# Attention max-row loads moved from the SP queue to the ScalarE queue, with the SP stack-load gating adjusted

A Trainium2 kernel in raw Bass, reviewed for correctness before it was run.

## The reference

~~~python
import numpy as np
import jax
import jax.numpy as jnp
def _softmax(x, axis=-1):
    return jax.nn.softmax(x, axis=axis)
def _gelu(x):
    return jax.nn.gelu(x, approximate=True)
def _silu(x):
    return jax.nn.silu(x)
def _sigmoid(x):
    return jax.nn.sigmoid(x)
def _layernorm(x, axis=-1, eps=1e-05):
    m = jnp.mean(x, axis=axis, keepdims=True)
    v = jnp.var(x, axis=axis, keepdims=True)
    return (x - m) / jnp.sqrt(v + eps)
def _scatter_add(tgt, idx, src, axis=0):
    return tgt.at[idx].add(src)
def _segment_sum(src, seg, n):
    return jax.ops.segment_sum(src, seg, n)
kernel_name = 'mk_xattn_ffn_d2_seqx_r8_52f7ee'
def setup_inputs(seed: int=0):
    np.random.seed(seed)
    _w = jnp.asarray
    def _rec_inputs():
        import jax
        import jax.numpy as jnp
        _rk = jax.random.key(seed)
        x = -0.0002928 + 1 * jax.random.normal(jax.random.fold_in(_rk, 1), (8, 256, 128), jnp.float32)
        _lenS = 256 - jax.random.randint(jax.random.fold_in(_rk, 7), (8,), 0, max(1, 256 // 4) + 1, jnp.int32)
        _lenS2 = 256 - jax.random.randint(jax.random.fold_in(_rk, 8), (8,), 0, max(1, 256 // 4) + 1, jnp.int32)
        _ctx_1024P = jax.random.normal(jax.random.fold_in(_rk, 11), (8, 16, 128), jnp.float32)
        _ctx_1024c = jax.random.dirichlet(jax.random.fold_in(_rk, 511), 0.3 * jnp.ones((16,), jnp.float32), (8, 256))
        _ctx_1024t = jnp.einsum('bsk,bkd->bsd', _ctx_1024c, _ctx_1024P)
        _ctx_1024t = _ctx_1024t * jax.lax.rsqrt(jnp.mean(jnp.square(_ctx_1024t)) + 1e-12) * 0.953939
        ctx_1024 = -1.39393e-06 + 0.999914 * (_ctx_1024t + 0.3 * jax.random.normal(jax.random.fold_in(_rk, 611), (8, 256, 128), jnp.float32))
        _validS = jnp.arange(256)[None, :] < _lenS[:, None]
        _validS2 = jnp.arange(256)[None, :] < _lenS2[:, None]
        _causal = jnp.tril(jnp.ones((256, 256), dtype=bool))
        mask_Bx1xSxS2_ik1 = jnp.where(jnp.broadcast_to(_validS2[:, None, None, :], (8, 1, 256, 256)), 1, 0).astype(jnp.int32)
        return (x, ctx_1024, mask_Bx1xSxS2_ik1)
    x, ctx_1024, mask_Bx1xSxS2_ik1 = _rec_inputs()
    def _L0_xattn_setup():
        import jax, jax.numpy as jnp
        import numpy as np
        D_MODEL = 128
        HEADS = 16
        HEAD_DIM = D_MODEL // HEADS
        key = jax.random.key(seed)
        ks = jax.random.split(key, 11)
        B, S = (2, 256)
        scale = 1.0 / np.sqrt(D_MODEL)
        inp = {'Q': jax.random.normal(ks[0], (B, S, D_MODEL), jnp.float32), 'K': jax.random.normal(ks[1], (B, S, D_MODEL), jnp.float32), 'V': jax.random.normal(ks[2], (B, S, D_MODEL), jnp.float32), 'Wq': jax.random.normal(ks[3], (D_MODEL, D_MODEL), jnp.float32) * scale, 'bq': jnp.zeros((D_MODEL,), jnp.float32), 'Wk': jax.random.normal(ks[4], (D_MODEL, D_MODEL), jnp.float32) * scale, 'bk': jnp.zeros((D_MODEL,), jnp.float32), 'Wv': jax.random.normal(ks[5], (D_MODEL, D_MODEL), jnp.float32) * scale, 'bv': jnp.zeros((D_MODEL,), jnp.float32), 'Wo': jax.random.normal(ks[6], (D_MODEL, D_MODEL), jnp.float32) * scale, 'bo': jnp.zeros((D_MODEL,), jnp.float32)}
        return inp
    _L0_xattn_all = _L0_xattn_setup()
    _L0_xattn_in = {k: v for k, v in _L0_xattn_all.items() if k in ('Wq', 'bq', 'Wk', 'bk', 'Wv', 'bv', 'Wo', 'bo')}
    del _L0_xattn_all
    def _L0_ffn_setup():
        import jax, jax.numpy as jnp
        import numpy as np
        B, S, D_MODEL, D_HIDDEN = (4, 256, 128, 512)
        def act_quant(x):
            scale = 127.0 / jnp.clip(jnp.max(jnp.abs(x), axis=-1, keepdims=True), 1e-05)
            return jnp.clip(jnp.round(x * scale), -128, 127) / scale
        def weight_quant(w):
            scale = 1.0 / jnp.clip(jnp.mean(jnp.abs(w)), 1e-05)
            return jnp.clip(jnp.round(w * scale), -1, 1) / scale
        def bit_linear(x, w):
            xq = x + jax.lax.stop_gradient(act_quant(x) - x)
            wq = w + jax.lax.stop_gradient(weight_quant(w) - w)
            return jnp.einsum('bsd,hd->bsh', xq, wq)
        def depthwise_conv1d(x_bcl, w, b):
            y = jax.lax.conv_general_dilated(x_bcl, w, window_strides=(1,), padding=[(1, 1)], dimension_numbers=('NCH', 'OIH', 'NCH'), feature_group_count=x_bcl.shape[1])
            return y + b[None, :, None]
        key = jax.random.key(seed)
        ks = jax.random.split(key, 5)
        lim1 = 1.0 / np.sqrt(D_MODEL)
        lim2 = 1.0 / np.sqrt(D_HIDDEN)
        limc = 1.0 / np.sqrt(3.0)
        return {'x': jax.random.normal(ks[0], (B, S, D_MODEL), dtype=jnp.float32), 'w1': jax.random.uniform(ks[1], (D_HIDDEN, D_MODEL), jnp.float32, -lim1, lim1), 'conv_w': jax.random.uniform(ks[2], (D_HIDDEN, 1, 3), jnp.float32, -limc, limc), 'conv_b': jax.random.uniform(ks[3], (D_HIDDEN,), jnp.float32, -limc, limc), 'w2': jax.random.uniform(ks[4], (D_MODEL, D_HIDDEN), jnp.float32, -lim2, lim2)}
    _L0_ffn_all = _L0_ffn_setup()
    _L0_ffn_in = {k: v for k, v in _L0_ffn_all.items() if k in ('w1', 'conv_w', 'conv_b', 'w2')}
    del _L0_ffn_all
    def _L1_xattn_setup():
        import jax, jax.numpy as jnp
        import numpy as np
        NUM_HEADS = 16
        D_MODEL = 128
        DEPTH = D_MODEL // NUM_HEADS
        def _split_heads(x):
            B, S, _ = x.shape
            return x.reshape(B, S, NUM_HEADS, DEPTH).transpose(0, 2, 1, 3)
        key = jax.random.key(seed)
        ks = jax.random.split(key, 12)
        B, S = (4, 256)
        q = jax.random.normal(ks[0], (B, S, D_MODEL), dtype=jnp.float32)
        k = jax.random.normal(ks[1], (B, S, D_MODEL), dtype=jnp.float32)
        v = jax.random.normal(ks[2], (B, S, D_MODEL), dtype=jnp.float32)
        mask = jax.random.randint(ks[3], (B, 1, S, S), 0, 2, dtype=jnp.int32)
        sc = 1.0 / np.sqrt(D_MODEL)
        Wq = jax.random.normal(ks[4], (D_MODEL, D_MODEL), dtype=jnp.float32) * sc
        Wk = jax.random.normal(ks[5], (D_MODEL, D_MODEL), dtype=jnp.float32) * sc
        Wv = jax.random.normal(ks[6], (D_MODEL, D_MODEL), dtype=jnp.float32) * sc
        Wo = jax.random.normal(ks[7], (D_MODEL, D_MODEL), dtype=jnp.float32) * sc
        bq = jnp.zeros((D_MODEL,), jnp.float32)
        bk = jnp.zeros((D_MODEL,), jnp.float32)
        bv = jnp.zeros((D_MODEL,), jnp.float32)
        bo = jnp.zeros((D_MODEL,), jnp.float32)
        return {'query': q, 'key': k, 'value': v, 'mask': mask, 'Wq': Wq, 'bq': bq, 'Wk': Wk, 'bk': bk, 'Wv': Wv, 'bv': bv, 'Wo': Wo, 'bo': bo}
    _L1_xattn_all = _L1_xattn_setup()
    _L1_xattn_in = {k: v for k, v in _L1_xattn_all.items() if k in ('Wq', 'bq', 'Wk', 'bk', 'Wv', 'bv', 'Wo', 'bo')}
    del _L1_xattn_all
    def _L1_ffn_setup():
        import jax, jax.numpy as jnp
        import numpy as np
        H = 128
        EH = 512
        E = 8
        TOP_K = 2
        EPS = 1e-09
        key = jax.random.key(seed)
        k1, k2, k3, k4 = jax.random.split(key, 4)
        s_h = 1.0 / np.sqrt(H)
        s_eh = 1.0 / np.sqrt(EH)
        return {'hidden_states': jax.random.normal(k1, (4, 256, H), dtype=jnp.float32), 'router_w': jax.random.uniform(k2, (E, H), jnp.float32, -s_h, s_h), 'fc1_w': jax.random.uniform(k3, (E, EH, H), jnp.float32, -s_h, s_h), 'fc2_w': jax.random.uniform(k4, (E, H, EH), jnp.float32, -s_eh, s_eh)}
    _L1_ffn_all = _L1_ffn_setup()
    _L1_ffn_in = {k: v for k, v in _L1_ffn_all.items() if k in ('router_w', 'fc1_w', 'fc2_w')}
    del _L1_ffn_all
    return {'x': x, 'ctx_1024': ctx_1024, 'mask_Bx1xSxS2_ik1': mask_Bx1xSxS2_ik1, 'L0_xattn_Wq': _L0_xattn_in['Wq'], 'L0_xattn_bq': _L0_xattn_in['bq'], 'L0_xattn_Wk': _L0_xattn_in['Wk'], 'L0_xattn_bk': _L0_xattn_in['bk'], 'L0_xattn_Wv': _L0_xattn_in['Wv'], 'L0_xattn_bv': _L0_xattn_in['bv'], 'L0_xattn_Wo': _L0_xattn_in['Wo'], 'L0_xattn_bo': _L0_xattn_in['bo'], 'L0_ffn_w1': _L0_ffn_in['w1'], 'L0_ffn_conv_w': _L0_ffn_in['conv_w'], 'L0_ffn_conv_b': _L0_ffn_in['conv_b'], 'L0_ffn_w2': _L0_ffn_in['w2'], 'L1_xattn_Wq': _L1_xattn_in['Wq'], 'L1_xattn_bq': _L1_xattn_in['bq'], 'L1_xattn_Wk': _L1_xattn_in['Wk'], 'L1_xattn_bk': _L1_xattn_in['bk'], 'L1_xattn_Wv': _L1_xattn_in['Wv'], 'L1_xattn_bv': _L1_xattn_in['bv'], 'L1_xattn_Wo': _L1_xattn_in['Wo'], 'L1_xattn_bo': _L1_xattn_in['bo'], 'L1_ffn_router_w': _L1_ffn_in['router_w'], 'L1_ffn_fc1_w': _L1_ffn_in['fc1_w'], 'L1_ffn_fc2_w': _L1_ffn_in['fc2_w']}
def reference(x, ctx_1024, mask_Bx1xSxS2_ik1, L0_xattn_Wq, L0_xattn_bq, L0_xattn_Wk, L0_xattn_bk, L0_xattn_Wv, L0_xattn_bv, L0_xattn_Wo, L0_xattn_bo, L0_ffn_w1, L0_ffn_conv_w, L0_ffn_conv_b, L0_ffn_w2, L1_xattn_Wq, L1_xattn_bq, L1_xattn_Wk, L1_xattn_bk, L1_xattn_Wv, L1_xattn_bv, L1_xattn_Wo, L1_xattn_bo, L1_ffn_router_w, L1_ffn_fc1_w, L1_ffn_fc2_w):
    import jax
    import jax.numpy as jnp
    def _L0_xattn_ref(Q, K, V, Wq, bq, Wk, bk, Wv, bv, Wo, bo):
        import jax, jax.numpy as jnp
        import numpy as np
        D_MODEL = 128
        HEADS = 16
        HEAD_DIM = D_MODEL // HEADS
        B, S, _ = Q.shape
        def proj(x, W, b):
            y = x @ W.T + b
            return y.reshape(B, S, HEADS, HEAD_DIM).transpose(0, 2, 1, 3)
        q = proj(Q, Wq, bq)
        k = proj(K, Wk, bk)
        v = proj(V, Wv, bv)
        scores = jnp.einsum('bhqd,bhkd->bhqk', q, k) / jnp.sqrt(jnp.asarray(HEAD_DIM, q.dtype))
        weights = jax.nn.softmax(scores, axis=-1)
        ctx = jnp.einsum('bhqk,bhkd->bhqd', weights, v)
        concat = ctx.transpose(0, 2, 1, 3).reshape(B, S, D_MODEL)
        return concat @ Wo.T + bo
    def _L0_ffn_ref(x, w1, conv_w, conv_b, w2):
        import jax, jax.numpy as jnp
        import numpy as np
        B, S, D_MODEL, D_HIDDEN = (4, 256, 128, 512)
        def act_quant(x):
            scale = 127.0 / jnp.clip(jnp.max(jnp.abs(x), axis=-1, keepdims=True), 1e-05)
            return jnp.clip(jnp.round(x * scale), -128, 127) / scale
        def weight_quant(w):
            scale = 1.0 / jnp.clip(jnp.mean(jnp.abs(w)), 1e-05)
            return jnp.clip(jnp.round(w * scale), -1, 1) / scale
        def bit_linear(x, w):
            xq = x + jax.lax.stop_gradient(act_quant(x) - x)
            wq = w + jax.lax.stop_gradient(weight_quant(w) - w)
            return jnp.einsum('bsd,hd->bsh', xq, wq)
        def depthwise_conv1d(x_bcl, w, b):
            y = jax.lax.conv_general_dilated(x_bcl, w, window_strides=(1,), padding=[(1, 1)], dimension_numbers=('NCH', 'OIH', 'NCH'), feature_group_count=x_bcl.shape[1])
            return y + b[None, :, None]
        h = bit_linear(x, w1)
        h = depthwise_conv1d(h.transpose(0, 2, 1), conv_w, conv_b)
        h = h.transpose(0, 2, 1)
        h = jax.nn.silu(h)
        return bit_linear(h, w2)
    def _L1_xattn_ref(query, key, value, mask, Wq, bq, Wk, bk, Wv, bv, Wo, bo):
        import jax, jax.numpy as jnp
        import numpy as np
        NUM_HEADS = 16
        D_MODEL = 128
        DEPTH = D_MODEL // NUM_HEADS
        def _split_heads(x):
            B, S, _ = x.shape
            return x.reshape(B, S, NUM_HEADS, DEPTH).transpose(0, 2, 1, 3)
        B, Sq, _ = query.shape
        q = _split_heads(query @ Wq + bq)
        k = _split_heads(key @ Wk + bk)
        v = _split_heads(value @ Wv + bv)
        scale = 1.0 / jnp.sqrt(jnp.asarray(DEPTH, q.dtype))
        logits = jnp.einsum('bhqd,bhkd->bhqk', q, k) * scale
        logits = logits + mask.astype(logits.dtype) * -1000000000.0
        attn = jax.nn.softmax(logits, axis=-1)
        out = jnp.einsum('bhqk,bhkd->bhqd', attn, v)
        out = out.transpose(0, 2, 1, 3).reshape(B, Sq, D_MODEL)
        return out @ Wo + bo
    def _L1_ffn_ref(hidden_states, router_w, fc1_w, fc2_w):
        import jax, jax.numpy as jnp
        import numpy as np
        H = 128
        EH = 512
        E = 8
        TOP_K = 2
        EPS = 1e-09
        orig_shape = hidden_states.shape
        flat = hidden_states.reshape(-1, H)
        gate_logits = flat @ router_w.T
        gate_probs = jax.nn.softmax(gate_logits, axis=-1)
        topk_w, topk_idx = jax.lax.top_k(gate_probs, TOP_K)
        topk_w = topk_w / jnp.maximum(topk_w.sum(-1, keepdims=True), EPS)
        w_te = jnp.einsum('tke,tk->te', jax.nn.one_hot(topk_idx, E, dtype=topk_w.dtype), topk_w)
        out = jnp.zeros_like(flat)
        for e in range(E):
            h = jax.nn.silu(flat @ fc1_w[e].T)
            y = h @ fc2_w[e].T
            out = out + w_te[:, e:e + 1] * y
        return out.reshape(orig_shape)
    x = x + _L0_xattn_ref(_layernorm(x, axis=-1), ctx_1024, ctx_1024, L0_xattn_Wq, L0_xattn_bq, L0_xattn_Wk, L0_xattn_bk, L0_xattn_Wv, L0_xattn_bv, L0_xattn_Wo, L0_xattn_bo)
    x = x + _L0_ffn_ref(_layernorm(x, axis=-1), L0_ffn_w1, L0_ffn_conv_w, L0_ffn_conv_b, L0_ffn_w2)
    x = x + _L1_xattn_ref(_layernorm(x, axis=-1), ctx_1024, ctx_1024, mask_Bx1xSxS2_ik1, L1_xattn_Wq, L1_xattn_bq, L1_xattn_Wk, L1_xattn_bk, L1_xattn_Wv, L1_xattn_bv, L1_xattn_Wo, L1_xattn_bo)
    x = x + _L1_ffn_ref(_layernorm(x, axis=-1), L1_ffn_router_w, L1_ffn_fc1_w, L1_ffn_fc2_w)
    return x
_drawn_inputs = setup_inputs
def setup_inputs(seed=0):
    import zlib
    import numpy as np
    out = dict(_drawn_inputs(seed))
    spreads = {'L0_xattn_bq': (0.0, 0.372),
     'L0_xattn_bk': (0.0, 0.8),
     'L0_xattn_bv': (0.0, 0.1),
     'L0_xattn_bo': (0.0, 0.1),
     'L1_xattn_bq': (0.0, 0.294),
     'L1_xattn_bk': (0.0, 0.8),
     'L1_xattn_bv': (0.0, 0.1),
     'L1_xattn_bo': (0.0, 0.1)}
    factors = {}
    for name, (base, spread) in spreads.items():
        noise = np.random.default_rng([zlib.crc32(name.encode()), seed]).standard_normal(out[name].shape)
        drawn = base * np.exp(spread * noise) if base else spread * noise
        out[name] = jnp.asarray(drawn.astype(out[name].dtype))
    for name, factor in factors.items():
        out[name] = (out[name] * factor).astype(out[name].dtype)
    return out
~~~

## The kernel before

This version passed the check below.

Parts that the change does not touch are left out, as marked.

~~~python
import numpy as np
import concourse.bass as bass
from concourse import mybir
from contextlib import ExitStack
F32 = mybir.dt.float32
F32R = mybir.dt.float32r
BF16 = mybir.dt.bfloat16
I32 = mybir.dt.int32
U32 = mybir.dt.uint32
ALU = mybir.AluOpType
ACT = mybir.ActivationFunctionType
AX = mybir.AxisListType
P = 128
DMA = 16
LN_EPS = 1e-5
QUANT_EPS = 1e-5
ROUND = 1.5 * 2.0 ** 23
MASK_A, MASK_B = 625.0 * 512.0, 3125.0
assert MASK_A * MASK_B == 1e9
STEPS = {
    "pv": (5, 5),
    "router": (None, 1),
# ... lines 23 to 49 left out
AT = [{stage: steps[layer] for stage, steps in STEPS.items()} for layer in range(2)]
def build(nc, inp, out):
    NB, S, D = inp["x"].shape
    NT = S // P
    H = 16
    DH = D // H
    SETS, HPS = 4, 4
    HR = P // HPS
    FF = inp["L0_ffn_w1"].shape[0]
    FC = FF // P
    E, EH, _ = inp["L1_ffn_fc1_w"].shape
    EC = EH // P
    GT = 4
    NTT = NB * NT
    NG = NTT // GT
    NTOK = NTT * P
    EARLY_B = NB - 3
    PACK, PACKS = 4, 4
    RING = PACK * PACKS
    EARLY = (EARLY_B * S * 2 // P - (E - 1)) // PACK * PACK
    TILES = NTOK * 2 // P + E - 1
    LATE = TILES - EARLY
    ROW = D + 2
    WR = 3
    SLOTS = ((E - 1) * NTT + TILES + RING - 1) // RING * RING * P
    QSCALE = float(1.0 / np.sqrt(np.float32(DH)))
    assert D == P and DH * H == D and SETS * HPS == H
    with ExitStack() as ctx:
        def sb(name, shape, dt=F32):
            return ctx.enter_context(nc.sbuf_tensor(name, shape, dt))
        def sem(name):
            return ctx.enter_context(nc.semaphore(name))
        ps = ctx.enter_context(nc.psum_tensor("ps", [P, 8, 512], F32))
        BANKS_S = (0, 1)
        BANKS_T = (2, 3, 4)
        BANK_O = (5, 6)
        BANK_M = 7
        BANK_W = (0, 1)
        BANK_X = (2, 3, 4)
        BANKS_E = ((2, 3), (5, 6))
        BANK_XT = 2
        BANK_Y = (3, 4)
# ... lines 92 to 121 left out
        EW = 2 * EC * P
# ... lines 123 to 126 left out
        DA = DH + 1
# ... lines 128 to 166 left out
        NR = E + TILES
# ... lines 168 to 199 left out
        q_dram = [nc.dram_tensor(f"q_dram{r}", (H, HR, S), F32).ap() for r in range(2)]
        k_dram = [nc.dram_tensor(f"k_dram{r}", (H, 3 * DH, S), F32).ap() for r in range(2)]
        slots_dram = nc.dram_tensor("slots_dram", (SLOTS, ROW), F32).ap()
        y_dram = nc.dram_tensor("y_dram", (2 * NTOK, D), F32).ap()
# ... lines 204 to 231 left out
        class Att:
            def __init__(self, n):
# ... lines 234 to 240 left out
                self.m_hi, self.m_split = s("m_hi"), s("m_split")
                self.mT_ps, self.mT_sb = s("mT_ps"), s("mT_sb")
                self.m_in = [s("m_in_half0"), s("m_in_half1")]
                self.t_ps, self.p_sb = s("t_ps"), s("p_sb")
# ... lines 245 to 334 left out
            hold(eng, s.st, b * 2 + 2)
            eng.tensor_scalar(ln_ve[:, 0:NT], ln_mv[:, 0:NT, 1], LN_EPS, None, ALU.add).then_inc(s.rstd, 1)
            eng.wait_ge(s.rstd, b * 2 + 1)
            eng.tensor_tensor(ln_rstd[:, 0:NT], ln_ve[:, 0:NT], minus_half[:, 0:NT], ALU.pow).then_inc(s.rstd, 1)
        def ln_apply(eng, s, b, add_bias=None):
            eng.wait_ge(s.rstd, b * 2 + 2)
            eng.wait_ge(s.xT, b)
            for i in range(NT):
                last = eng.tensor_scalar(xn[:, i, :], x_tile(b, i), ln_mv[:, i, 0:1], ln_rstd[:, i:i + 1],
                                         ALU.subtract, ALU.mult)
            last.then_inc(s.xn, 1)
            if add_bias is not None:
                eng.wait_ge(s.xn, b + 1)
                eng.tensor_tensor(x_tiles(b), x_tiles(b),
                                  add_bias[:, None, :].to_broadcast([P, NT, D]), ALU.add).then_inc(s.q, 1)
        def quant_factors(eng, s, b):
            eng.wait_ge(s.xn, b + 1)
            eng.tensor_reduce(qa[:, :, 0], xn[:, :, :], AX.X, ALU.max, apply_absolute_value=True).then_inc(s.q, 1)
            eng.wait_ge(s.q, b * 6 + 1)
            eng.tensor_scalar(qa[:, :, 1], qa[:, :, 0], QUANT_EPS, 1.0 / 127.0, ALU.max, ALU.mult).then_inc(s.q, 1)
            eng.wait_ge(s.q, b * 6 + 2)
            eng.reciprocal(qa[:, :, 2], qa[:, :, 1]).then_inc(s.q, 1)
        def quantise_rows(eng, s, b):
            hold(eng, s.q, b * 6 + 3)
            for i in range(NT):
                last = eng.tensor_scalar(xn[:, i, :], xn[:, i, :], qa[:, i, 2:3], ROUND, ALU.mult, ALU.add)
            last.then_inc(s.q, 1)
            hold(eng, s.q, b * 6 + 4)
            eng.tensor_scalar(xn[:, :, :], xn[:, :, :], ROUND + 127.0, ROUND - 128.0, ALU.min, ALU.max).then_inc(s.q, 1)
            hold(eng, s.q, b * 6 + 5)
            for i in range(NT):
                last = eng.tensor_scalar(xn[:, i, :], xn[:, i, :], ROUND, qa[:, i, 1:2], ALU.subtract, ALU.mult)
            last.then_inc(s.q, 1)
        def xn_transposes(eng, s, b, bank, col, ready):
            eng.wait_ge(*ready)
            for i in range(NT):
                last = eng.transpose(ps[:, bank, col + i * P:col + (i + 1) * P], xn[:, i, :], ident[:, :])
            last.then_inc(s.xT, 1)
        def stack_loads(eng, a, b, r, half):
            sets = slice(2 * half, 2 * half + 2)
            q_src = q_dram[r].rearrange("(s j) w q -> (j w) s q", j=HPS)
            eng.dma_start(q_stack[r][:, sets, :].bitcast(F32), q_src[:, sets, :]).then_inc(a.stack[half], DMA)
            for j in range(HPS):
                k_src = k_dram[r].rearrange("(s j) w q -> j w s q", j=HPS)[j]
                eng.dma_start(k_blocks[r][j * HR + DH:(j + 1) * HR, sets, j, :].bitcast(F32),
                              k_src[:, sets, :]).then_inc(a.stack[half], DMA)
        def max_loads(eng, a, b, r, half):
            eng.wait_ge(a.mT_sb, b * 2 + half + 1)
            for part in range(2):
                eng.dma_start(q_stack[r][part:part + (HPS - 1) * HR + 1:HR, 2 * half:2 * half + 2, :].bitcast(F32),
                              maxT[part * HPS:(part + 1) * HPS, half, :, :]).then_inc(a.m_in[half], DMA)
        def context_load(eng, a, b):
            eng.dma_start(ctx_in[:, :, :], inp["ctx_1024"][bass.ds(b, 1)].rearrange("o (i p) d -> p (o i) d", p=P)
                          ).then_inc(a.ctx_in, DMA)
        def mask_load(eng, a, b):
            m_src = inp["mask_Bx1xSxS2_ik1"][bass.ds(b, 1)]
            eng.dma_start(mask_in[:, :, :], m_src.rearrange("o u (i p) k -> p (o u i) k", p=P)).then_inc(a.k_in, DMA)
        def expert_load(eng, e):
            eng.dma_start(fc_raw[e % 4][:, 0, :].rearrange("p (c d) -> p c d", c=EC),
                          inp["L1_ffn_fc1_w"][e].rearrange("(c p) d -> p c d", p=P)).then_inc(fc_loaded[e % 4], DMA)
            eng.dma_start(fc_raw[e % 4][:, 1, :], inp["L1_ffn_fc2_w"][e]).then_inc(fc_loaded[e % 4], DMA)
        def in_packs(s):
            return len([j for j in range(TILES) if j // PACK % PACKS == s])
        def pack_landed(j):
            g = j // PACK
            return landed[g % PACKS], (g // PACKS * PACK + min(PACK, TILES - g * PACK)) * DMA
        def table_values(eng, part, row):
            n = (EARLY, LATE)[part]
            top = ((E - 1) * EW, SLOTS - P)[row]
            _, values = nc.values_load_multi_w_load_instructions(
                t_tab[part][0:1, row, 0:n], engines=[eng.engine], min_val=0, max_val=top,
                skip_runtime_bounds_check_because="sums of counts that add up to two for each token")
            return values
        def attention_sync(eng, l, part, between={}):
            a = att[l]
            def body(b, r):
                if exists(b + 2) and (l == 1 or after(b, -2)):
                    if after(b, -2):
                        eng.wait_ge(a.cT_ps, b + 2)
                    else:
                        eng.wait_ge(att[0].cT_ps, NB)
                    context_load(eng, a, b + 2)
                    if l == 1:
                        if after(b, -2):
                            eng.wait_ge(a.k_q, b + 2)
                        mask_load(eng, a, b + 2)
                if exists(b + 1):
                    if exists(b - 1):
                        eng.wait_ge(a.t_ps, b * 16)
                    stack_loads(eng, a, b + 1, 1 - r, 1)
                if exists(b):
                    max_loads(eng, a, b, r, 1)
                if exists(b + 2):
                    eng.wait_ge(a.qk_lo, b + 3)
                    if after(b, -1):
                        for half in range(2):
                            eng.wait_ge(a.stack[half], (b + 1) * 5 * DMA)
                    elif l == 1:
                        for half in range(2):
                            eng.wait_ge(att[0].stack[half], NB * 5 * DMA)
                    eng.dma_start(q_dram[r][:, DH:HR, :].rearrange("h w q -> h (w q)"),
                                  qk_parts[:, 0:3, :].bitcast(F32).rearrange("p t q -> p (t q)")).then_inc(a.to_dram, DMA)
                    eng.dma_start(k_dram[r][:, :, :].rearrange("h w q -> h (w q)"),
                                  qk_parts[:, 3:6, :].bitcast(F32).rearrange("p t q -> p (t q)")).then_inc(a.to_dram, DMA)
                    hold(eng, a.to_dram, (b + 3) * 2 * DMA)
                    if exists(b):
                        eng.wait_ge(a.t_ps, b * 16 + 8)
                    else:
                        if l == 0:
                            eng.wait_ge(stack_zeroed, r + 1)
                            eng.wait_ge(zero_stored, 2 * DMA)
                        else:
                            eng.wait_ge(att[0].t_ps, NB * 16)
                    stack_loads(eng, a, b + 2, r, 0)
                if exists(b + 1):
                    max_loads(eng, a, b + 1, 1 - r, 0)
            bodies(eng, body, part, between)
        @block.sync
        def _(eng):
            x_src = inp["x"].rearrange("b (i p) d -> p (b i) d", p=P)
            def x_load(half):
                t = slice(half * NB * NT // 2, (half + 1) * NB * NT // 2)
                eng.dma_start(x_res[:, t, :], x_src[:, t, :]).then_inc(x_loaded[half], DMA)
            x_load(0)
            for n, w in enumerate("qkvo"):
                eng.dma_start(w_raw[:, n, :], inp[f"L0_xattn_W{w}"]).then_inc(w_loaded, DMA)
            context_load(eng, att[0], 0)
            x_load(1)
            for l in range(2):
                eng.dma_start(bq[l][:, :], inp[f"L{l}_xattn_bq"].rearrange("(p o) -> p o", o=1)).then_inc(bias_loaded, DMA)
                eng.dma_start(bk[l][:, :], inp[f"L{l}_xattn_bk"].rearrange("(p o) -> p o", o=1)).then_inc(bias_loaded, DMA)
                eng.dma_start(bv[l][:, :], inp[f"L{l}_xattn_bv"].rearrange("(p o) -> p o", o=1)).then_inc(bias_loaded, DMA)
                eng.dma_start(bo[l][:, :], inp[f"L{l}_xattn_bo"].partition_broadcast(P)).then_inc(bias_loaded, DMA)
            eng.wait_ge(const_ready, 2)
            for r in range(2):
                eng.dma_start(q_dram[r][:, 0:DH, :], zeros[:, :]).then_inc(zero_stored, DMA)
            for n, dst in enumerate((w_raw[:, 4, :], wk[1][:, :], wv[1][:, :], wo[1][:, :])):
                eng.dma_start(dst, inp[f"L1_xattn_W{'qkvo'[n]}"]).then_inc(w1_loaded, DMA)
            eng.dma_start(ffn_raw[:, 0, :, :], inp["L0_ffn_w1"].rearrange("(c p) d -> p c d", p=P)).then_inc(ffn_loaded, DMA)
            eng.dma_start(ffn_raw[:, 1, :, :], inp["L0_ffn_w2"].rearrange("d (c p) -> d c p", p=P)).then_inc(ffn_loaded, DMA)
            eng.dma_start(conv_w[:, :, :], inp["L0_ffn_conv_w"].rearrange("(c p) o k -> p (c o) k", p=P)).then_inc(ffn_loaded, DMA)
            eng.dma_start(conv_b[:, :], inp["L0_ffn_conv_b"].rearrange("(c p) -> p c", p=P),
                          allow_slow_non_contiguous=True).then_inc(ffn_loaded, DMA)
            eng.dma_start(router_raw[:, :], inp["L1_ffn_router_w"]).then_inc(ffn_loaded, DMA)
            attention_sync(eng, 0, "main 0")
            eng.wait_ge(consts, 1)
            eng.dma_start(slots_dram.rearrange("(p t r) w -> p t (r w)", p=P, r=RING),
                          x_ring[:, None, :, :].rearrange("p o r w -> p o (r w)").to_broadcast(
                              [P, SLOTS // P // RING, RING * ROW])).then_inc(zero_stored, DMA)
            eng.wait_ge(wT_ps, 6)
            eng.wait_ge(wT_sb, 2)
            for e in range(4):
                expert_load(eng, e)
            attention_sync(eng, 1, "head")
            attention_sync(eng, 1, "main 1")
            def rows_load(j, first):
                g = j // PACK
                if g >= PACKS and j % PACK == 0:
                    eng.wait_ge(y_out[g % PACKS], g // PACKS * PACK * DMA)
                eng.dma_start(x_ring[:, j % RING, :], slots_dram[bass.ds(first, P), :]).then_inc(landed[g % PACKS], DMA)
            a = att[1]
            eng.wait_ge(t_ready, 1)
            firsts = table_values(eng, 0, 1)
            eng.wait_ge(a.scattered, EARLY_B * 2 * NT * DMA)
            for j in range(EARLY):
                rows_load(j, firsts[j])
            eng.wait_ge(t_ready, 2)
            firsts = table_values(eng, 1, 1)
            eng.wait_ge(a.scattered, NB * 2 * NT * DMA)
            for j in range(EARLY, TILES):
                rows_load(j, firsts[j - EARLY])
            for s in range(PACKS):
                eng.wait_ge(y_out[s], in_packs(s) * DMA)
            y_src = y_dram.rearrange("(k p n) d -> p k (n d)", k=2, p=P)
            for g in range(NG):
                eng.dma_start(y_back[:, g, :, :], y_src[:, :, g * GT * D:(g + 1) * GT * D]).then_inc(landed[g], DMA)
            dst = out.rearrange("b (i p) d -> p (b i) d", p=P)
            for g in range(NG):
                eng.wait_ge(y_added, 2 * g + 2)
                eng.dma_start(dst[:, g * GT:(g + 1) * GT, :], x_res[:, g * GT:(g + 1) * GT, :]).then_inc(out_stored, DMA)
            eng.wait_ge(out_stored, NG * DMA)
        def route_members(eng, t, r):
            a = att[1]
            eng.wait_ge(a.r_top, 3 * t + 3)
            eng.tensor_tensor(r_gap[:, :], r_top[:, :, 0], r_top[:, :, 1], ALU.subtract).then_inc(a.r_gap, 1)
            if after(t, 0):
                eng.wait_ge(a.rank_ps, t)
            eng.tensor_tensor(r_member[r][:, :, :], r_pick[:, 0, :, :], r_pick[:, 1, :, :], ALU.add).then_inc(a.r_member, 1)
            eng.tensor_copy(r_before[r][:, 0, :], r_before[1 - r][:, NT, :])
            eng.wait_ge(a.r_member, t * 3 + 1)
            eng.tensor_tensor(r_before[r][:, 1, :], r_before[1 - r][:, NT, :], r_member[r][:, 0, :], ALU.add
                              ).then_inc(a.r_member, 1)
            eng.wait_ge(a.r_member, t * 3 + 2)
            eng.tensor_tensor(r_before[r][:, 2, :], r_before[r][:, 1, :], r_member[r][:, 1, :], ALU.add
                              ).then_inc(a.r_member, 1)
        def row_copies(eng, t, r):
            a = att[1]
            if after(t, 1):
                eng.wait_ge(a.scattered, (t - 1) * 2 * NT * DMA)
            for k in range(2):
                eng.tensor_copy(rows[:, r, k, :, D].bitcast(I32), ids[:, k, bass.ds(t * NT, NT)])
            eng.wait_ge(ln_a1.xn, t + 1)
            eng.tensor_copy(rows[:, r, 1, :, 0:D], rows[:, r, 0, :, 0:D]).then_inc(a.rows, 1)
        def route_weights(eng, t, r):
            a = att[1]
# ... lines 540 to 668 left out
                eng.wait_ge(consts, 2)
                eng.affine_select(out=tri[:, :], in_=tri[:, :], compare_op=ALU.is_gt, fill=0.0, base=0,
                                  pattern=[[1, P]], channel_multiplier=-1).then_inc(consts, 1)
                eng.wait_ge(consts, 5)
                eng.tensor_copy(t_iota[:, :], t_num[:, :]).then_inc(consts, 1)
                eng.wait_ge(consts, 6)
                for w in range(2):
                    eng.tensor_scalar(t_limit[:, w, :], t_iota[:, 0:NTT], float(P), w * (P - 1.0), ALU.mult, ALU.add)
                eng.affine_select(out=t_upto[:, :, :], in_=t_upto[:, :, :], compare_op=ALU.is_ge, fill=0.0, base=0,
                                  pattern=[[1, E], [-1, E]], channel_multiplier=0).then_inc(consts, 1)
            def constants_and_bias():
                add_output_bias()
                routing_constants()
            attention_gpsimd(eng, 0, "main 0", {-2: constants_and_bias})
            attention_gpsimd(eng, 0, "tail")
            attention_gpsimd(eng, 1, "head")
            for b in range(NB):
                ln_power(eng, ln_f0, b)
                ln_apply(eng, ln_f0, b, bo[1])
            attention_gpsimd(eng, 1, "main 1")
            moe_gpsimd(eng)
        def ffn_silu(eng, b, r):
            if after(b, 0):
                eng.wait_ge(g_ps, b * NT)
            for c in range(FC):
                eng.wait_ge(h_ps, b * 2 + c // 2 + 1)
                last = eng.activation(f_act[:, c, :], hidden_ps(r, c), ACT.Silu, bias=conv_b[:, c:c + 1])
            last.then_inc(h_act, 1)
        def expert_copies(eng, e):
            for w in range(2):
                eng.wait_ge(fc_ps, 2 * e + w + 1)
                at = e * EW + w * EC * P
                eng.activation(experts[:, at:at + EC * P], ps[:, BANKS_E[e % 2][w], :], ACT.Copy).then_inc(fc_done, 1)
            if e + 4 < E:
                expert_load(eng, e + 4)
        def ffn_weight_copies(eng, k):
            eng.wait_ge(wT_ps, k + 2)
            bank = (BANK_X + BANK_O)[k]
            if k < 3:
                dst = w1T[:, k, :, :].rearrange("p c h -> p (c h)")
            else:
                dst = w2T[:, :, :].rearrange("p c h -> p (c h)") if k == 3 else routerT[:, :]
            eng.activation(dst, ps[:, bank, 0:dst.shape[-1]], ACT.Copy).then_inc(wT_sb, 1)
        def logits_copy(eng, t, r):
            a = att[1]
            eng.wait_ge(a.r_ps, t + 1)
            if after(t, 1):
                eng.wait_ge(a.r_top, 3 * (t - 1))
            eng.activation(r_log[r][:, :, :].rearrange("p i e -> p (i e)"), ps[:, BANK_M, 0:NT * E],
                           ACT.Copy).then_inc(a.r_log, 1)
        def gap_tanh(eng, t):
            a = att[1]
            eng.wait_ge(a.r_gap, t + 1)
            eng.activation(r_gap[:, :], r_gap[:, :], ACT.Tanh, scale=0.5).then_inc(a.r_half, 1)
        def router_input(eng, t):
            a = att[1]
            eng.wait_ge(ln_a1.xT, t + 1)
            if after(t, 0):
                eng.wait_ge(a.r_ps, t)
            eng.activation(r_x[:, :], ps[:, BANK_M, 0:S], ACT.Copy).then_inc(a.r_x, 1)
        def rank_copy(eng, t):
            a = att[1]
            eng.wait_ge(a.rank_ps, t + 1)
            if after(t, 0):
                eng.wait_ge(a.slot, t * 7)
            if t == EARLY_B:
                eng.wait_ge(t_ready, 1)
            eng.activation(r_rank[:, :, :].rearrange("p n e -> p (n e)"), ps[:, BANK_M, S:S + (NT + 1) * E],
                           ACT.Copy).then_inc(a.rank_sb, 1)
        def attention_scalar(eng, l, part, between={}):
            a, at = att[l], AT[l]
            s = (ln_a0, ln_a1)[l]
            def body(b, r):
                for n in range(H):
                    if exists(b):
                        eng.wait_ge(a.t_ps, b * 16 + n + 1)
                        if n % HPS == 0 and (n >= 8 or after(b, 0)):
                            eng.wait_ge(a.pv, b * 4 + n // HPS - 1)
                        eng.activation(probs[:, n // HPS % 2, n % HPS, :, :].rearrange("p k q -> p (k q)"),
                                       ps[:, head_bank(BANKS_T, n)[0], :], ACT.Exp).then_inc(a.p_sb, 1)
                    if l == 0 and n == at["a_x"] and exists(b - 2):
                        eng.wait_ge(s.xT, b - 1)
                        eng.activation(one(xnT_all, b - 2), ps[:, BANK_M, 0:S], ACT.Copy).then_inc(s.xs, 1)
                    if l == 1 and n == at["a_log"] and exists(b - 2):
                        logits_copy(eng, b - 2, r)
                    if n == at["a_ctx"] and exists(b + 2):
                        eng.wait_ge(a.cT_ps, b + 3)
                        eng.activation(ctxT[r][:, :], ps[:, misc_bank(l, b), 0:S], ACT.Copy).then_inc(a.cT_sb, 1)
                    if n == at["a_max1"] and exists(b):
                        max_copy(b, 1)
                    if n == at["a_out1"] and exists(b - 1):
                        out_copy(b - 1, 1)
                    if n == at["a_norm"] and exists(b - 1):
                        eng.wait_ge(a.nT_ps, b)
                        eng.activation(o_normT[:, :], ps[:, BANK_O[1], 0:S], ACT.Copy).then_inc(a.nT_sb, 1)
                    if n == at["a_v"] and exists(b + 1):
                        eng.wait_ge(a.v_ps, b + 2)
                        if exists(b - 1):
                            eng.wait_ge(a.pv, b * 4)
                        elif l == 1:
                            eng.wait_ge(att[0].pv, NB * 4)
                        eng.activation(v_heads[1 - r][:, :, :, 0:DH],
                                       ps[:, BANK_M, 0:NT * D].rearrange("p (i h d) -> p i h d", i=NT, d=DH),
                                       ACT.Copy).then_inc(a.v_sb, 1)
                    if n == at["a_qk"] and exists(b + 2):
                        eng.wait_ge(a.qk_ps, b + 3)
                        if after(b, -2):
                            eng.wait_ge(a.to_dram, (b + 2) * 2 * DMA)
                        elif l == 0:
                            eng.wait_ge(bias_ready, 2)
                        for w, bias in enumerate((bq[l], bk[l])):
                            last = eng.activation(qk_parts[:, 4 * w:4 * w + 2, :],
                                                  ps[:, misc_bank(l, b), None, w * S:(w + 1) * S].to_broadcast([P, 2, S]),
                                                  ACT.Identity, bias=bias[:, 0:1])
                        last.then_inc(a.qk_hi, 1)
                    if l == 1 and b == -1 and n % 2 == 1:
                        expert_copies(eng, n // 2)
                    if l == 0 and isinstance(b, int) and b == -1 and 9 <= n < 14:
                        ffn_weight_copies(eng, n - 9)
                    if l == 0 and isinstance(b, int) and b == NB and n == 5:
                        eng.wait_ge(a.pv, NB * 4 - 1)
                        ffn_silu(eng, 0, 0)
                    if l == 1 and n == 12 and exists(b - 2):
                        gap_tanh(eng, b - 2)
                    if n == at["a_out0"] and exists(b):
                        out_copy(b, 0)
                    if n == at["a_max0"] and exists(b + 1):
                        max_copy(b + 1, 0)
                    if l == 1 and n == at["a_mask"] and exists(b + 1):
                        eng.wait_ge(a.kT_ps, b + 2)
                        eng.activation(mask_k[1 - r][:, :, :].rearrange("p k q -> p (k q)"), ps[:, BANK_M, :],
                                       ACT.Copy, scale=-1.0 / MASK_A).then_inc(a.kT_sb, 1)
                    if l == 1 and n == at["a_x"] and exists(b - 1):
                        router_input(eng, b - 1)
                    if l == 1 and n == at["a_x"] and exists(b - 2):
                        rank_copy(eng, b - 2)
            def max_copy(b, half):
                eng.wait_ge(a.mT_ps, b * 2 + half + 1)
                if after(b, 0):
                    eng.wait_ge(a.m_in[half], b * 2 * DMA)
                elif l == 1:
                    eng.wait_ge(att[0].m_in[half], NB * 2 * DMA)
                bank = (BANK_M, BANK_O[0])[half]
                eng.activation(maxT[:, half, :, :].rearrange("p s q -> p (s q)"), ps[0:2 * HPS, bank, :],
                               ACT.Copy).then_inc(a.mT_sb, 1)
            def out_copy(b, half):
                eng.wait_ge(a.pv, b * 4 + 2 * half + 2)
                if after(b, 0):
                    eng.wait_ge(a.oT_ps, b * 2)
                eng.activation(o_raw[:, half, :], ps[:, BANK_O[half], 0:S], ACT.Copy).then_inc(a.o_sb, 1)
            bodies(eng, body, part, between)
        def moe_scalar(eng):
            a = att[1]
            def token_copy(j):
                eng.wait_ge(m_xT_ps, j + 1)
                if j >= 2:
                    eng.wait_ge(m_up, j - 1)
                eng.activation(m_xT[:, j % 2, :], ps[:, BANK_XT, 0:P], ACT.Copy).then_inc(m_xT_sb, 1)
            def silu(j):
                eng.wait_ge(m_up, j + 1)
                if j >= 2:
                    eng.wait_ge(m_y_ps, j - 1)
                eng.activation(m_h[:, j % 2, :, :].rearrange("p c t -> p (c t)"), ps[:, BANK_W[j % 2], :],
                               ACT.Silu).then_inc(m_act, 1)
            def y_copy(j):
                eng.wait_ge(m_y_ps, j + 1)
                eng.wait_ge(m_xT_ps, j + 1)
                eng.activation(x_ring[:, j % RING, 0:D], ps[:, BANK_Y[j % 2], 0:D], ACT.Copy,
                               scale=x_ring[:, j % RING, D + 1:D + 2]).then_inc(m_y_sb, 1)
            def step(j):
                if j + 2 < TILES:
                    token_copy(j + 2)
                if j + 1 < TILES:
                    silu(j + 1)
                y_copy(j)
            token_copy(0)
            eng.wait_ge(a.pv, NB * 4)
            eng.wait_ge(a.oT_ps, (NB - 1) * 2)
            eng.activation(o_raw[:, 1, :], ps[:, BANK_O[1], 0:S], ACT.Copy).then_inc(a.o_sb, 1)
            logits_copy(eng, NB - 2, 0)
            token_copy(1)
            silu(0)
            step(0)
            eng.wait_ge(a.nT_ps, NB)
            eng.activation(o_normT[:, :], ps[:, BANK_O[1], 0:S], ACT.Copy).then_inc(a.nT_sb, 1)
            gap_tanh(eng, NB - 2)
            step(1)
            rank_copy(eng, NB - 2)
            step(2)
            step(3)
            router_input(eng, NB - 1)
            step(4)
            logits_copy(eng, NB - 1, 1)
            step(5)
            step(6)
            gap_tanh(eng, NB - 1)
            rank_copy(eng, NB - 1)
            for j in range(7, TILES):
                step(j)
        def ffn_scalar(eng):
            def rounding(b):
                eng.wait_ge(g_stat, b * 5 + 5)
                eng.wait_ge(g_int, b * 2 * NT)
                for i in range(NT):
                    eng.activation(f_round[:, i, :], ps[:, 4 + i, :], ACT.Copy, scale=fa[:, 1, i:i + 1],
                                   bias=ROUND).then_inc(g_round, 1)
            def int_copy(b):
                for i in range(NT):
                    eng.wait_ge(gi_ps, b * NT + NT)
                    eng.wait_ge(fy_ps, b)
                    eng.activation(f_intT[:, i, :, :].rearrange("p c t -> p (c t)"),
                                   ps[:, 6, i * 256:(i + 1) * 256].bitcast(BF16), ACT.Copy).then_inc(gi_sb, 1)
            def xT_copy(b):
                eng.wait_ge(ln_f0.xT, b + 1)
                eng.activation(one(xnT_all, b), ps[:, 6, 0:S], ACT.Copy).then_inc(ln_f0.xs, 1)
            def step(b, r):
                if exists(b + 1):
                    ffn_silu(eng, b + 1, 1 - r)
                if exists(b - 1):
                    int_copy(b - 1)
                if exists(b):
                    rounding(b)
                if exists(b - 2):
                    xT_copy(b - 2)
            ffn_steps(eng, step, {NB - 2: lambda: attention_scalar(eng, 1, "head"),
                                  1: lambda: attention_scalar(eng, 0, "tail")})
            xT_copy(NB - 1)
        @block.scalar
        def _(eng):
            eng.wait_ge(wT_ps, 1)
            eng.activation(wq[0][:, :], ps[:, BANK_M, 0:D], ACT.Copy, scale=QSCALE)
            for n, w in enumerate((wk, wv, wo)):
                last = eng.activation(w[0][:, :], ps[:, BANK_M, (n + 1) * D:(n + 2) * D], ACT.Copy)
            last.then_inc(wT_sb, 1)
            eng.wait_ge(bias_loaded, 8 * DMA)
# ... lines 904 to 1251 left out
        def weighted_v(eng, l, b, r, st):
            a = att[l]
            eng.wait_ge(a.p_sb, b * 16 + st * HPS + HPS)
            if st == 0:
# ... lines 1256 to 1258 left out
                else:
                    eng.wait_ge(a.mT_sb, 2)
            if st == 2 and after(b, 0):
                eng.wait_ge(a.x_new, b)
# ... lines 1263 to 1270 left out
        def attention_tensor(eng, l, part, between={}):
# ... lines 1272 to 1274 left out
            M = BANK_M
            def body(b, r):
                if l == 0 and isinstance(b, int) and b == 0:
                    eng.wait_ge(wT_sb, 7)
                for n in range(H):
                    if exists(b + 1):
                        scores(b + 1, 1 - r, n)
                    if n % HPS == at["pv"] % HPS:
                        if n == at["pv"] % HPS:
                            if exists(b - 1):
                                weighted_v(eng, l, b - 1, 1 - r, 3)
                        elif exists(b):
                            weighted_v(eng, l, b, r, (n - at["pv"]) // HPS)
                    if exists(b):
# ... lines 1289 to 1328 left out
            def extras(b, r, n):
# ... lines 1330 to 1342 left out
                if n == at["ctx"] and exists(b + 2):
                    eng.wait_ge(a.ctx_in, (b + 3) * DMA)
                    if l == 1 and exists(b - 2):
                        eng.wait_ge(a.r_log, b - 1)
                    elif exists(b):
                        eng.wait_ge(a.mT_sb, b * 2 + 1)
                    elif exists(b + 1):
                        eng.wait_ge(a.qk_lo, 1)
                    if l == 1 and not after(b, -2):
# ... lines 1352 to 1359 left out
                if n == at["qk"] and exists(b + 2):
                    eng.wait_ge(a.cT_sb, b + 3)
                    if l == 0:
                        eng.wait_ge(src_ln.xs, NB // 2 if after(b, -2) else NB // 4)
                    elif not after(b, -1):
                        eng.wait_ge(src_ln.xs, 1 if b == -2 else NB)
                    xT = xnT_all[:, bass.ds(b + 2, 1), :].rearrange("p o t -> p (o t)")
# ... lines 1367 to 1369 left out
                if n == at["v"] and exists(b + 1):
                    if exists(b + 2):
                        eng.wait_ge(a.qk_lo, b + 3)
                    else:
                        eng.wait_ge(*((a.mT_sb, b * 2 + 1) if l == 0 else (a.r_log, b - 1)))
                    for i in range(NT):
                        mm = eng.matmul(ps[:, M, i * D:(i + 1) * D], ctxT[1 - r][:, i * P:(i + 1) * P], wv[l][:, :],
# ... lines 1377 to 1398 left out
                if l == 1 and n == at["x"] and exists(b - 1):
                    if exists(b + 1):
                        eng.wait_ge(a.mT_sb, b * 2 + 3)
                    elif exists(b - 2):
                        eng.wait_ge(a.r_log, b - 1)
                    if exists(b - 2):
                        rank_sums(eng, b - 2, r)
                    row_transposes(eng, b - 1, 1 - r)
                if exists(b - 1):
                    if n == at["outT"]:
                        if exists(b):
                            eng.wait_ge(a.mT_sb, b * 2 + 2)
                        out_transposes(eng, l, b - 1)
                    if n == at["normT"]:
# ... lines 1413 to 1602 left out
_INPUTS = (
# ... lines 1604 to 1609 left out
def kernel(**inputs):
# ... lines 1611 to 1614 left out
    for name in _INPUTS:
        a = np.ascontiguousarray(inputs[name])
        arrays[name] = a
        aps[name] = nc.dram_tensor(name, a.shape, mybir.dt.from_np(a.dtype), kind="ExternalInput").ap()
    out = nc.dram_tensor("out", inputs["x"].shape, F32, kind="ExternalOutput").ap()
# ... lines 1620 to 1623 left out
~~~

## The change

The row maxima that ScalarE copies into `maxT` have to be written by DMA into two rows of each head's block in `q_stack`. These DMAs were issued from the SP queue, where their wait on `mT_sb` stood in front of later context, stack and DRAM transfers. The new version issues them from ScalarE directly after the copy that produces the data, so SP runs ahead freely. At batch 0 SP takes an explicit `eng.wait_ge(a.mT_sb, 1)` before the half-1 stack load, replacing the wait that `max_loads` used to supply there.

~~~diff
--- before.py
+++ after.py
@@ -420,11 +420,11 @@
                         mask_load(eng, a, b + 2)
                 if exists(b + 1):
                     if exists(b - 1):
                         eng.wait_ge(a.t_ps, b * 16)
+                    elif exists(b):
+                        eng.wait_ge(a.mT_sb, 1)
                     stack_loads(eng, a, b + 1, 1 - r, 1)
-                if exists(b):
-                    max_loads(eng, a, b, r, 1)
                 if exists(b + 2):
                     eng.wait_ge(a.qk_lo, b + 3)
                     if after(b, -1):
                         for half in range(2):
@@ -445,10 +445,8 @@
                             eng.wait_ge(zero_stored, 2 * DMA)
                         else:
                             eng.wait_ge(att[0].t_ps, NB * 16)
                     stack_loads(eng, a, b + 2, r, 0)
-                if exists(b + 1):
-                    max_loads(eng, a, b + 1, 1 - r, 0)
             bodies(eng, body, part, between)
         @block.sync
         def _(eng):
             x_src = inp["x"].rearrange("b (i p) d -> p (b i) d", p=P)
@@ -754,9 +752,9 @@
                     if n == at["a_ctx"] and exists(b + 2):
                         eng.wait_ge(a.cT_ps, b + 3)
                         eng.activation(ctxT[r][:, :], ps[:, misc_bank(l, b), 0:S], ACT.Copy).then_inc(a.cT_sb, 1)
                     if n == at["a_max1"] and exists(b):
-                        max_copy(b, 1)
+                        max_copy(b, r, 1)
                     if n == at["a_out1"] and exists(b - 1):
                         out_copy(b - 1, 1)
                     if n == at["a_norm"] and exists(b - 1):
                         eng.wait_ge(a.nT_ps, b)
@@ -792,26 +790,27 @@
                         gap_tanh(eng, b - 2)
                     if n == at["a_out0"] and exists(b):
                         out_copy(b, 0)
                     if n == at["a_max0"] and exists(b + 1):
-                        max_copy(b + 1, 0)
+                        max_copy(b + 1, 1 - r, 0)
                     if l == 1 and n == at["a_mask"] and exists(b + 1):
                         eng.wait_ge(a.kT_ps, b + 2)
                         eng.activation(mask_k[1 - r][:, :, :].rearrange("p k q -> p (k q)"), ps[:, BANK_M, :],
                                        ACT.Copy, scale=-1.0 / MASK_A).then_inc(a.kT_sb, 1)
                     if l == 1 and n == at["a_x"] and exists(b - 1):
                         router_input(eng, b - 1)
                     if l == 1 and n == at["a_x"] and exists(b - 2):
                         rank_copy(eng, b - 2)
-            def max_copy(b, half):
+            def max_copy(b, r, half):
                 eng.wait_ge(a.mT_ps, b * 2 + half + 1)
                 if after(b, 0):
                     eng.wait_ge(a.m_in[half], b * 2 * DMA)
                 elif l == 1:
                     eng.wait_ge(att[0].m_in[half], NB * 2 * DMA)
                 bank = (BANK_M, BANK_O[0])[half]
                 eng.activation(maxT[:, half, :, :].rearrange("p s q -> p (s q)"), ps[0:2 * HPS, bank, :],
                                ACT.Copy).then_inc(a.mT_sb, 1)
+                max_loads(eng, a, b, r, half)
             def out_copy(b, half):
                 eng.wait_ge(a.pv, b * 4 + 2 * half + 2)
                 if after(b, 0):
                     eng.wait_ge(a.oT_ps, b * 2)
~~~

## The check

The check is the build for the chip, then a run in the instruction-level simulator with its race detector on. The run must end, and the outputs must be finite and agree with the reference within bounds. The ways it can end:

A. it passes
B. a data race: two accesses to the same memory (SBUF, PSUM or DRAM) that nothing orders, a PSUM bank conflict among them
C. a semaphore race: a wait that different increments can meet, or an increment or clear that is not ordered with a wait and can change what the wait sees
D. deadlock or hang: instructions wait on each other for ever, whether the build finds the cycle, the simulator stops, or the run times out
E. NaN or inf turns up in an output or on the way
F. wrong values: finite, but they differ from the reference by more than the check allows
G. a read of memory that was never written or still holds another tile's data, or an access out of bounds
H. the build refuses the kernel: no space, an operand or instruction that the hardware rules do not allow, or a check of the builder such as low-precision accumulation
I. the chip stops the program with an error

## The review, before the run

The move does two things. It changes the issuer of the DMAs into `q_stack`, and it removes the SP waits `mT_sb >= 2b+2` and `mT_sb >= 2b+3` from every trip. The second carries more risk, because later SP work may have leaned on those waits.

**Producer to DMA.** `max_copy` increments `mT_sb` in the order (0,0), (0,1), (1,0), and so on. Copy (b, half) is therefore number 2b+half+1, which is the value `max_loads` waits for. ScalarE waits on its own completed activation before the DMA reads `maxT`. Safe.

**Reuse of `maxT`.** The next copy of the same half waits `a.m_in[half], b * 2 * DMA`, which is all earlier increments. Layer 1 starts on `att[0].m_in[half], NB * 2 * DMA`. Safe, and `m_in` cannot mix two trips.

**Write after write on `q_stack`.** `stack_loads` writes all rows, and `max_loads` then overwrites two per head. Sharing the SP queue never ordered these: the Trainium skill's page "DMA: Bandwidth & Descriptors" says the same queue does not order two DMAs. The order comes from data: `stack[half]`, first-pass scores, max, transposes, `mT_ps`, `max_copy`. That chain is unchanged. It also puts the first-pass reads before the overwrite.

**Overwrite by the next batch.** `stack_loads(b+2, r, 0)` waits `t_ps >= 16b+8`, and half 1 of b+1 waits `t_ps >= 16b`. The second-pass scores must already have consumed `m_in`, so the max DMA has landed.

**Buffer index.** SP used (b, r, 1) and (b+1, 1-r, 0). The ScalarE calls are `max_copy(b, r, 1)` and `max_copy(b + 1, 1 - r, 0)`. Both call sites are updated, and the argument order matches `max_loads(eng, a, b, r, half)`.

**`stack[1]` counts.** Each batch adds 80 per half. PE waits for 80(b+1) in body b-1, presumably at head 8.
- For b >= 1, SP issues the increments of b+1 only after `t_ps >= 16b`, at the end of that PE body.
- At b = 0 there is no `t_ps` wait. Without a replacement, 80 could be met by a mix of batches 0 and 1. The added `elif exists(b): eng.wait_ge(a.mT_sb, 1)` restores the old gate: previously `max_loads(0, ·, 0)` ended body -1 with that wait.
- It suffices if the half-0 max transposes follow head 8 in PE order. They need heads 0 to 7 and come after ctx, qk and v in `BANK_M`. The unchanged version relied on the same fact.

**`stack[0]` counts.** Batch 1 is issued in body -1 after `qk_lo >= 2`, with no max load before it in either version. Later batches follow `t_ps >= 16b+8`, after PE passed 80(b+2) at head 0 of body b.

**DRAM reuse.** Writing `q_dram[r]` still waits both halves at 80(b+1). By the counts above, those increments finish before any of batch b+1.

**SP running ahead.** `context_load` keeps `cT_ps`, and `mask_load` keeps `k_q`. After layer 0, SP can arrive once `t_ps >= 16(NB-2)` instead of `mT_sb >= 2·NB`. The slot clear has `consts`, expert loads have `wT_ps` and `wT_sb`, and layer 1 has `att[0].cT_ps`, `att[0].stack` and `att[0].t_ps`. The MoE loads wait on `t_ready` and `scattered`. None needs the removed wait, unless an unshown allocation overlaps.

**Deadlock.** SP only loses waits, apart from the relocated one. `mT_sb >= 1` needs stack halves 0 and 1 of batch 0, both issued earlier. ScalarE waits only for its own finished copy and earlier DMAs.

**Legality and values.** ScalarE already issues DMAs in `expert_load`. The same page places plain DMAs from SP and ACT on hardware descriptor generation. Access patterns and dtypes are unchanged, and so is the arithmetic.

The place that deserves the least trust is the half-1 stack load at b = 0, where one small count stands for PE having passed its `stack[1]` wait. Next is SP's earlier arrival after layer 0.

A 89%, B 4%, C 3%, D 1%, E 0.5%, F 1%, G 0.5%, H 0.5%, I 0.5%

Forecast: A

## The result

The version passed the check. It also gave the right result on a Trainium2 chip.

## An earlier try

An earlier version of this change failed with a semaphore race:

~~~text
SemaphoreRace: SP (I-112) increments semaphore 157:a0_stack_half1 from 80 to 96 and is not ordered after PE (I-5799)'s wait for it >= 80, which can be met by SP (I-94) (incremented it to 32), SP (I-95) (incremented it to 48), SP (I-96) (incremented it to 64), SP (I-97) (incremented it to 80) and also by SP (I-95) (incremented it to 48), SP (I-96) (incremented it to 64), SP (I-97) (incremented it to 80) and this update: on hardware the wait may pass after either.
~~~

From that version to this one:

~~~diff
--- before.py
+++ after.py
@@ -415,18 +415,20 @@
                         eng.wait_ge(att[0].cT_ps, NB)
                     context_load(eng, a, b + 2)
                     if l == 1:
                         if after(b, -2):
                             eng.wait_ge(a.k_q, b + 2)
                         mask_load(eng, a, b + 2)
                 if exists(b + 1):
                     if exists(b - 1):
                         eng.wait_ge(a.t_ps, b * 16)
+                    elif exists(b):
+                        eng.wait_ge(a.mT_sb, 1)
                     stack_loads(eng, a, b + 1, 1 - r, 1)
                 if exists(b + 2):
                     eng.wait_ge(a.qk_lo, b + 3)
                     if after(b, -1):
                         for half in range(2):
                             eng.wait_ge(a.stack[half], (b + 1) * 5 * DMA)
                     elif l == 1:
                         for half in range(2):
                             eng.wait_ge(att[0].stack[half], NB * 5 * DMA)
~~~

## Which parts matter

Each of these was run through the same check:

- the change without its part at lines 424 to 426 (from `stack_loads(eng, a, b + 1, 1 - r, 1)`) of the kernel before: failed with a semaphore race ("SemaphoreRace: SP (I-112) increments semaphore 157:a0_stack_half1 from 80 to 96 and is not ordered after PE (I-5849)'s wait for it >= 80, which can be met by SP (I-94) (incremented it to 32), SP (I-95) (incremented it to 48), SP (I-96) (incremented it to 64), SP (I-97) (incremented it to 80) and also by SP (I-95) (incremented it to 48), SP (I-96) (incremented it to 64), SP (I-97) (incremented it to 80) and this update: on hardware the wait may pass after either.")
- the change without its part at lines 449 to 450 (from `if exists(b + 1):`) of the kernel before: failed with a data race ("RaceCondition: Single-core race (core 0) / WRITE(q_stacks) without proper synchronization with prior op WRITE(q_stacks) that updates a0_m_in_half0 to 16, but this WRITE only waited on a0_m_in_half0 >= 0. Both are SDMA packets (numbered per (queue, engine) ring, over the whole run, in the order their producers registered them): prior is packets on HWDGE queue of Activation (qActDynamicHW) engines 0,1,2,3 (#0 on engine 0); current is packets on HWDGE queue of SP (qSPDynamicHW) engines 0,1,2,3 (#46 on engine 0): different DMA queues, and nothing but a waite")

## Why

**The half-1 stack load at `b == 0`.** This is the riskiest place. Each `stack_loads` call makes five DMAs on `a.stack[half]`, so each batch adds 80 per half. `stack[1]` receives its first five increments at `b == -1` for batch 0. The sixth increment, from 80 to 96, is the first load of batch 1 at `b == 0`.

For later trips, `eng.wait_ge(a.t_ps, b * 16)` stands in front of the load. At `b == 0`, `exists(b - 1)` is false, so that wait is skipped.

The kernel before had a gate here by position. `max_loads(eng, a, b + 1, 1 - r, 0)` ended the body at `b == -1`, and its own wait came to `mT_sb >= 0*2 + 0 + 1`, that is 1. SP passed it before starting the body at `b == 0`. The new `elif exists(b): eng.wait_ge(a.mT_sb, 1)` puts the same number back.

It works through PE. ScalarE's first `mT_sb` increment waits for `mT_ps >= 1`. The passing run shows that a wait for `mT_sb >= 1` is ordered after PE's wait for `stack[1] >= 80`. The PE lines that fix this order are left out above.

**What a slip costs.** The earlier try lacked only these two lines and failed with a semaphore race. The tool names "from 80 to 96" and PE's "wait for it >= 80". In the tool's second set, batch 1's first load supplies 16 of the 80 while one load of batch 0 is still missing from the count. The Trainium skill's "DMA: Bandwidth & Descriptors" describes the same effect for two DMAs in flight on one semaphore.

Leaving out the part at lines 424 to 426 gives the same race. That version still has SP's `max_loads(eng, a, b, r, 1)`, but it stands after the stack load, so its wait comes too late to be a gate. That version also issues half 1 from two engines, so the earlier try is the cleaner proof.

**One issuer for each max load.** The call added to `max_copy` and the two calls removed from SP belong together. With lines 449 to 450 kept, ScalarE and SP both write the same rows of `q_stack`. The tool reports an unordered write against a write, on "different DMA queues", where the later one "only waited on a0_m_in_half0 >= 0".

**`maxT` to DMA.** `max_loads` still begins with `eng.wait_ge(a.mT_sb, b * 2 + half + 1)`, which equals the number of the copy just issued. The engine that writes `maxT` now also issues the DMA, and this wait is what orders the two. Dropping it was not run.

**Reuse of `maxT`.** The next copy of a half waits for `b * 2 * DMA`. That is every earlier increment of that `m_in`, two DMAs a batch.

**Buffer index.** `max_copy(b, r, 1)` and `max_copy(b + 1, 1 - r, 0)` select the same `q_stack[r]` as the removed SP calls. A swapped index was not run.

**Not settled.** No run shows a gate other than `mT_sb >= 1`, the removal of lines 425 to 426 left out alone, or any gain in speed.

## On a chip

The version gave the right result on a Trainium2 chip, so the values were right there for the inputs that were run. A right result on the chip would not by itself prove the semaphores sound: the DMA skill page says a count can be filled by a later DMA's early engine completions, which depends on timing. The claim that the order holds in every timing rests on the race detector's pass.

## The review in hindsight

The forecast was right. The deciding step was counting `stack[1]` at `b == 0`: the review saw that no `t_ps` wait applies there, and that "80 could be met by a mix of batches 0 and 1". It traced the old gate to `max_loads(0, ·, 0)` at the end of body -1, and that gate's value is the 1 in the new `elif`. The earlier try failed with exactly that mix, at the place the review said deserved the least trust.

The sufficiency of the gate was left conditional, "if the half-0 max transposes follow head 8 in PE order". That was fair, since those PE lines are left out; the passing run closed it. The review also checked that both SP call sites had moved with their indices, and the run with lines 449 to 450 kept shows why the half-0 call could not stay behind.

## What to carry to other kernels

When DMAs move from one engine's queue to another, list every wait that leaves the old queue with them, and ask which later instruction on that queue depended on it. Check the first trips separately, where a steady-state wait such as the one on `t_ps` is skipped. For a semaphore that several batches of DMAs share, check what keeps the next batch from being issued before the previous one's count is complete, for instance a signal that the consumer has passed its wait for it; without that the count can be met by a mix. Remove the old issue in the same change, because two queues writing the same rows are not ordered unless a wait orders them.
